# A change to a kernel

A Trainium2 kernel in raw Bass. Each change is traced through the code before it is run; then its result is given, and at the end why.

## The inputs

From the reference program:

~~~python
kernel_name = 'mk_adaln_d1_jaxref_r8_39fba8'
_drawn_inputs = setup_inputs
def setup_inputs(seed: int=0):
    np.random.seed(seed)
    _w = jnp.asarray
    def _L0_attn_setup():
        import jax, jax.numpy as jnp
        import numpy as np
        N_HEADS = 16
        def _alibi_causal_mask(T, n_heads, dtype):
            slopes = (1.0 / jnp.power(2.0, jnp.arange(1, n_heads + 1, dtype=dtype)))[:, None, None]
            idx = jnp.arange(T)
            rel = (idx[None, :] - idx[:, None]).astype(dtype)
            alibi = jnp.tril(rel)
            causal = jnp.where(idx[None, :] > idx[:, None], -jnp.inf, 0.0).astype(dtype)
            return (alibi + causal)[None, :, :] * slopes
        key = jax.random.key(seed)
        ks = jax.random.split(key, 5)
        B, T, C = (2, 256, 128)
        scale = 0.02
        return {'x': jax.random.normal(ks[0], (B, T, C), dtype=jnp.float32), 'W_attn': jax.random.normal(ks[1], (C, 3 * C), dtype=jnp.float32) * scale, 'b_attn': jax.random.normal(ks[2], (3 * C,), dtype=jnp.float32) * scale, 'W_proj': jax.random.normal(ks[3], (C, C), dtype=jnp.float32) * scale, 'b_proj': jax.random.normal(ks[4], (C,), dtype=jnp.float32) * scale}
    _L0_attn_in = _L0_attn_setup()
    def _L0_ffn_setup():
        import jax, jax.numpy as jnp
        import numpy as np
        B, S, D, F_DIM, E, TOPK = (2, 128, 128, 512, 8, 2)
        key = jax.random.key(seed)
        k0, k1, k2, k3 = jax.random.split(key, 4)
        hidden_states = jax.random.normal(k0, (B, S, D), dtype=jnp.float32)
        router_w = jax.random.normal(k1, (E, D), dtype=jnp.float32) * 0.02
        w1 = jax.random.normal(k2, (E, F_DIM, D), dtype=jnp.float32) * 0.02
        w2 = jax.random.normal(k3, (E, D, F_DIM), dtype=jnp.float32) * 0.02
        expert_scale = jnp.ones((E,), dtype=jnp.float32)
        return {'hidden_states': hidden_states, 'router_w': router_w, 'w1': w1, 'w2': w2, 'expert_scale': expert_scale}
    _L0_ffn_in = _L0_ffn_setup()
    _L0_c = _w((lambda *s: np.random.randn(*s).astype(np.float32) * 0.05)(1, 128))
    _L0_wmod = _w((lambda *s: np.random.randn(*s).astype(np.float32) * 0.05)(128, 6 * 128) * 128 ** (-0.5))
    _d = {'L0_attn_x': _L0_attn_in['x'], 'L0_attn_W_attn': _L0_attn_in['W_attn'], 'L0_attn_b_attn': _L0_attn_in['b_attn'], 'L0_attn_W_proj': _L0_attn_in['W_proj'], 'L0_attn_b_proj': _L0_attn_in['b_proj'], 'L0_ffn_router_w': _L0_ffn_in['router_w'], 'L0_ffn_w1': _L0_ffn_in['w1'], 'L0_ffn_w2': _L0_ffn_in['w2'], 'L0_ffn_expert_scale': _L0_ffn_in['expert_scale'], 'L0_c': _L0_c, 'L0_wmod': _L0_wmod}
    _x0 = _d['L0_attn_x']
    _d['L0_attn_x'] = jax.random.normal(jax.random.fold_in(jax.random.key(seed), 1), (1, 2048, 128), dtype=_x0.dtype)
    del _x0
    return _d
def setup_inputs(seed=0):
    import zlib
    import numpy as np
    out = dict(_drawn_inputs(seed))
    spreads = {'L0_ffn_expert_scale': (1.0, 0.6)}
    factors = {'L0_attn_W_attn': 8.0,
     'L0_attn_b_attn': 8.0,
     'L0_attn_W_proj': 8.0,
     'L0_attn_b_proj': 8.0,
     'L0_ffn_router_w': 7.208,
     'L0_ffn_w1': 6.346,
     'L0_ffn_w2': 6.311,
     'L0_c': 5.332,
     'L0_wmod': 5.65}
    for name, (base, spread) in spreads.items():
        noise = np.random.default_rng([zlib.crc32(name.encode()), seed]).standard_normal(out[name].shape)
        drawn = base * np.exp(spread * noise) if base else spread * noise
        out[name] = jnp.asarray(drawn.astype(out[name].dtype))
    for name, factor in factors.items():
        out[name] = (out[name] * factor).astype(out[name].dtype)
    return out
~~~

## The kernel

This version passes the check below. Parts that the changes do not touch are left out, as marked.

~~~python
from contextlib import ExitStack
import numpy as np
import concourse.bass as bass
from concourse import mybir
T, C, H, D = 2048, 128, 16, 8
P = 128
NT = T // P
CW = 512
NC_ = T // CW
TPC = CW // P
HG = 4
G = H // HG
# ... lines 13 to 16 left out
PAIRS = HG // 2
HALF = P // 2
PRODUCTS = 6
# ... lines 20 to 22 left out
STEPS = [(j, kbs) for j in range(NC_) for kbs in [[kb] for kb in range(TPC * j)] + [[TPC * j], [TPC * j + 1, TPC * j + 3], [TPC * j + 2]]]
NSTEP = len(STEPS)
START = [[s[0] for s in STEPS].index(j) for j in range(NC_)] + [NSTEP]
# ... lines 26 to 28 left out
NTASK = len(TASKS)
# ... lines 30 to 44 left out
    for piece in (parts[:len(parts) // 2], parts[len(parts) // 2:]):
        joined = []
        for kb, a, c0, c1 in piece:
# ... lines 48 to 57 left out
def plan(first):
# ... lines 59 to 64 left out
    for p in range(NSTEP):
        row = []
# ... lines 67 to 75 left out
def turns(p, first, last):
    found = []
    for u in range(2 * NC_ if not last else NC_):
        settled = TSTART[u % NC_ + 1] + NTASK * (u // NC_) + (SETTLE0 if first and u < NC_ else SETTLE)
        if first and u == 0:
            at = -1
        elif settled <= (0 if first else LEAD):
            continue
        else:
            steps = [q for q in range(NSTEP) if PLAN[first][q][-1] >= settled]
# ... lines 86 to 91 left out
SUMS_OUT, SUMS_IN, INVERT, INVERSE_OUT, INVERSE_IN = 4, 6, 7, 9, 11
SCALE_AT = [13, 14, 20, 21]
# ... lines 94 to 105 stand in the diff
NTILES = [TOPK * (n1 - n0) + E - 1 for n0, n1 in PARTS]
MOST = max(NTILES)
BASE = [sum(NTILES[:k]) for k in range(NPART + 1)]
TILES = BASE[NPART]
TILE_PART = [k for k in range(NPART) for _ in range(NTILES[k])]
# ... lines 111 to 115 left out
LATE_ROUTE = {10: 0, 12: 1, 13: 2, 14: 3, 15: 4, 21: 5}
LATE_EXP = {11: 0, 16: 1}
# ... lines 118 to 121 left out
def take(e, s, n):
    e.wait_ge(s, n)
    e.sem_inc(s, -n)
class Own:
    def __init__(self, e, s):
        self.e, self.s, self.n = e, s, 0
    def inc(self, ins):
        self.n += 1
        ins.then_inc(self.s, 1)
        return self.n
    def wait(self, n=None):
        self.e.wait_ge(self.s, self.n if n is None else n)
    def reset(self):
        self.wait()
        self.e.sem_inc(self.s, -self.n)
        self.n = 0
def build(nc, a):
# ... lines 139 to 141 left out
    with ExitStack() as ctx:
        def sb(name, shape, dt=fp32):
            return ctx.enter_context(nc.sbuf_tensor(name, shape, dt))
# ... lines 145 to 147 left out
        def sem(name):
            return ctx.enter_context(nc.semaphore(name))
# ... lines 150 to 185 left out
        aug0 = sb("aug0", [P, 2, PAIRS, T], bf16)
        aug1 = sb("aug1", [P, 2, PAIRS, T], bf16)
        q_aug, k_aug = ([x[:, k, :, :] for x in (aug0, aug1)] for k in range(2))
        part = sb("part", [P, 2, TPC * HG, NC_])
        nmax = sb("nmax", [P, 2, TPC, HG])
        nres = sb("nres", [P, 2, TPC, HG])
        nmp = sb("nmp", [P, 2, TPC, HG, 3], bf16)
# ... lines 193 to 197 left out
        rows = sb("rows", [3 * HG, 2, CW], bf16)
        tick = sb("tick", [P, 32])
        pause = sb("pause", [P, PAUSE])
# ... lines 201 to 207 stand in the diff
        mine3 = sb("mine3", [P, 1])
        lmax = sb("lmax", [P, NT])
# ... lines 210 to 242 left out
        yfin = raw[:, :, :].rearrange("p a t -> p (a t)").rearrange("p (n k c) -> p n k c", k=TOPK, c=C)
        b1 = ctx.enter_context(nc.psum_tensor("b1", [P, RING1, CW], fp32))
        b2 = ctx.enter_context(nc.psum_tensor("b2", [P, RING2, CW], fp32))
# ... lines 246 to 251 stand in the diff
        k_dram = nc.dram_tensor("k_scratch", (P, PRODUCTS, T), bf16, kind="Internal").ap()
        x_in = [sem(f"x_in{c}") for c in range(NC_)]
        c_in, wmod_in, w_in, mask_in, late_in = sem("c_in"), sem("wmod_in"), sem("w_in"), sem("mask_in"), sem("late_in")
        res_s, piece2_s = sem("res_s"), sem("piece2_s")
        modc_s, bqk_s, gate_ps = sem("modc_s"), sem("bqk_s"), sem("gate_ps")
        dve_s, act_s, pool_s = sem("dve_self"), sem("act_self"), sem("pool_self")
        dve_g, pool_g = sem("dve_group"), sem("pool_group")
        y3_s, proj_in, bias_s = sem("y3_s"), sem("proj_in"), sem("bias_s")
        silu_c, silbc_s, mod_ps, gate_s = sem("silu_c"), sem("silbc_s"), sem("mod_ps"), sem("gate_s")
        var_s, rstd_s, xn_s, xT_ps, hT_s = sem("var_s"), sem("rstd_s"), sem("xn_s"), sem("xT_ps"), sem("hT_s")
        qk_ps, v_ps, q32_s, v_s, piece_s = sem("qk_ps"), sem("v_ps"), sem("q32_s"), sem("v_s"), sem("piece_s")
        piece_out = [sem(f"piece_out{c}") for c in range(NC_)]
        aug0_in = [sem(f"aug0_in{c}") for c in range(NC_)]
        aug_in, aug_free, const_in = sem("aug_in"), sem("aug_free"), [sem("const_in0"), sem("const_in1")]
        s1_ready, s1_free = sem("s1_ready"), sem("s1_free")
        nmax_s, nmp_s = sem("nmax_s"), sem("nmp_s")
        s2_ready, exp_done = sem("s2_ready"), sem("exp_done")
        rows_s, rows_in = sem("rows_s"), [sem("rows_in0"), sem("rows_in1")]
        pv_done, yT_s, yn_s = sem("pv_done"), sem("yT_s"), sem("yn_s")
        v_used, v_ready = sem("v_used"), sem("v_ready")
# ... lines 272 to 277 stand in the diff
        both_s, count_ps, place_s, sent_in = sem("both_s"), sem("count_ps"), sem("place_s"), [sem(f"sent_in{k}") for k in range(NPART)]
        xt_in, w1s_in = [sem(f"xt_in{k}") for k in range(ROWS_DEEP)], [sem(f"w1s_in{k}") for k in range(DEEP)]
        w2s_s, tT_ps, tT_s, up_ps, silu_s, down_ps, yt_s = (sem(n) for n in ("w2s_s", "tT_ps", "tT_s", "up_ps", "silu_s", "down_ps", "yt_s"))
        y_out = [sem(f"y_out{k}") for k in range(OUT_DEEP)]
        y_in = [sem(f"y_in{n}") for n in range(NT)]
        joined = sem("joined")
        lg_ps, lg_s, pe_s, d_s, ed_s = sem("lg_ps"), sem("lg_s"), sem("pe_s"), sem("d_s"), sem("ed_s")
        stored = sem("stored")
# ... lines 286 to 296 stand in the diff
            for half in range(2):
                rows_ = slice(HALF * half + ALIBI0, HALF * half + MAX0)
                for k, aug in enumerate((q_aug, k_aug)):
                    src = a["alibi"][k].rearrange("r (g b s) t -> g s r b t", b=PAIRS, s=2)
                    e.dma_start(aug[buf][rows_, :, :], src[g, half]).then_inc(done, 16)
        def send_rows(e, u, buf, halves=(0, 1)):
            t0 = (u % NC_) * CW
            for half in halves:
                for b in range(PAIRS):
                    row, n = HALF * half + MAX0, 3 * (PAIRS * half + b)
                    e.dma_start(q_aug[buf][row:row + 3, b, t0:t0 + CW], rows[n:n + 3, u % 2, :]).then_inc(rows_in[u % 2], 16)
        def unit_y(j):
# ... lines 309 to 314 stand in the diff
            return first and u < NC_
        @block.sync
        def _(sp):
            loads = [(x_sb[:, TPC * c:TPC * (c + 1), :], x_v[:, TPC * c:TPC * (c + 1), :], x_in[c]) for c in range(NC_)]
            loads[1:1] = [(ident[:, :], a["ident"], w_in), (wqkv[:, :], a["wqkv"], w_in), (bqk[:, :], a["bqk"], w_in),
                          (bv_bc[:, :], a["bv"].to_broadcast([P, C]), w_in)]
            for half in range(2):
                k = slice(HALF * half, HALF * half + HALF)
                for dst, src in ((diag32[k, 0, :, :], a["ident"]), (diag32[k, 1, :, :], a["mask"][:, CW - P:CW]), (maskT[k, :, :], a["maskT"])):
                    loads.append((dst, src.rearrange("(h p) k -> p h k", h=2), mask_in))
            for dst, src, done in loads:
                sp.dma_start(dst, src).then_inc(done, 16)
            def constant_rows(k):
                load_alibi(sp, k, k, const_in[k])
                for half in range(2):
                    sp.dma_start(k_aug[k][HALF * half + MAX0:HALF * half + ROWS2, :, :], a["ones3"][:, 0:PAIRS, :]).then_inc(const_in[k], 16)
            constant_rows(0)
            for c in range(NC_ + 1):
                if c < NC_:
# ... lines 334 to 336 left out
                    sp.dma_start(q_dram[:, 0:3, t], q_p[:, 0:1, :].to_broadcast([P, 3, CW])).then_inc(piece_out[c], 16)
                    sp.dma_start(q_dram[:, 3:5, t], q_p[:, 1:2, :].to_broadcast([P, 2, CW])).then_inc(piece_out[c], 16)
                    sp.dma_start(q_dram[:, 5:6, t], q_p[:, 2:3, :]).then_inc(piece_out[c], 16)
                    sp.dma_start(k_dram[:, 0:3, t], k_p).then_inc(piece_out[c], 16)
                    sp.dma_start(k_dram[:, 3:5, t], k_p[:, 0:2, :]).then_inc(piece_out[c], 16)
                    sp.dma_start(k_dram[:, 5:6, t], k_p[:, 0:1, :]).then_inc(piece_out[c], 16)
                if c:
                    sp.wait_ge(piece_out[c - 1], 6 * 16)
                    load_stack(sp, 0, 0, c - 1, c, aug0_in[c - 1])
            def group(g, first, last):
                for p in range(-1, NSTEP):
                    if first and p == 0:
                        constant_rows(1)
# ... lines 350 to 359 stand in the diff
                        rows_of = slot_dram.rearrange("(p q) c -> p (q c)", q=TILES)
                        for q0 in range(0, TILES, NT):
                            q1 = min(q0 + NT, TILES)
                            sp.dma_start(rows_of[:, q0 * C:q1 * C], slots[:, 0:q1 - q0, :].rearrange("p n c -> p (n c)")).then_inc(blank_out, 16)
                    if g and p == SUMS_OUT:
# ... lines 365 to 376 stand in the diff
                            sp.wait_ge(tables_s, 1)
                        else:
                            sp.wait_ge(yn_s, NC_ * (g - 1))
# ... lines 380 to 385 stand in the diff
            group(0, True, False)
            for h in range(HG):
                for g in range(G):
                    row = 32 * h + D * g
                    sp.dma_start(wproj[row:row + D, :], a["wproj"][32 * h:32 * h + D, g, :]).then_inc(proj_in, 16)
            sp.dma_start(bproj[:, :], a["wproj"][D:D + 1, 0, :].to_broadcast([P, C])).then_inc(proj_in, 16)
# ... lines 392 to 395 left out
            def load_tile(j):
                k, x, part_ = j % DEEP, j % ROWS_DEEP, TILE_PART[j]
                if j == BASE[part_]:
                    sp.wait_ge(place_s, part_ + 1)
# ... lines 400 to 403 left out
                if j == BASE[part_]:
                    sp.wait_ge(sent_in[part_], 16 * TOPK * (PARTS[part_][1] - PARTS[part_][0]))
# ... lines 406 to 411 left out
            def store_output(n0, n1):
                sp.wait_ge(joined, n1)
                sp.dma_start(o_v[:, n0:n1, :], x_sb[:, n0:n1, :]).then_inc(stored, 16)
# ... lines 415 to 427 left out
        def _(pe):
# ... lines 429 to 435 left out
            def turn_tokens(tokens, c, out, done):
                for i in range(TPC):
                    last = nc.tensor.transpose(out[:, i * P:(i + 1) * P], tokens[:, TPC * c + i, :], ident[:, :])
                last.then_inc(done, 1)
# ... lines 440 to 470 left out
            def project(c, i):
                if i == 0:
                    pe.wait_ge(y3_s, c + 1)
# ... lines 474 to 485 left out
            def logits(c):
                pe.wait_ge(hT_s, NC_ + c + 1)
                pe.wait_ge(late_in, 5 * 16)
                if 0 < c < NC_ - 1:
                    pe.wait_ge(lraw_s, c)
                for i in range(TPC):
                    t = (TPC * c + i) * P
# ... lines 493 to 499 stand in the diff
                mm(out[:, 0:n_b * E], lowerb[:, :], both[:, n0:n1, :], start=True, stop=False, skip_group_check=True)
                for i in range(n_b):
                    later = [P, n_b - i, E]
                    last = mm(out[:, (i + 1) * E:(n_b + 1) * E], full[:, :], both[:, n0 + i:n0 + i + 1, :].to_broadcast(later),
# ... lines 504 to 507 left out
            def group(g, first, last):
                n_task = [0]
                at = [0 if first else LEAD]
                def mask_out(pair, at_, table, cols):
                    for h, (c0, c1) in enumerate(cols):
                        for half in range(2):
# ... lines 514 to 516 left out
                def pass1(upto):
                    while at[0] < upto:
                        k = at[0]
                        j, c, rs, b = TASKS[k % NTASK]
                        buf = (g + k // NTASK) % 2
# ... lines 522 to 563 left out
                def value_products(p, b):
                    g_, q = (g, p - 1) if p else (g - 1, NSTEP - 1)
                    j, kbs = STEPS[q]
                    if b == 0:
                        pe.wait_ge(exp_done, HG * (NSTEP * g_ + q + 1))
                        if kbs[0] == 0 and (g_ or j):
                            pe.wait_ge(yT_s, NC_ * g_ + j)
# ... lines 571 to 579 left out
                def scores(p, b):
                    j, kbs = STEPS[p]
                    for half in range(2):
                        wait_slot(half)
                    pair = [b2[:, (len(freed) + half) % RING2, :] for half in range(2)]
                    at_ = 0
                    for kb in kbs:
                        w = width(j, kb)
                        done = []
# ... lines 589 to 592 left out
                        if kb >= TPC * j:
                            done = [mask_out(pair, at_, maskT, ((0, HALF), (0, P)))]
                        at_ += w
                    done[-1].then_inc(s2_ready, 2)
# ... lines 597 to 599 left out
                def step(p):
# ... lines 601 to 605 left out
                    if p < NSTEP:
                        j, kbs = STEPS[p]
                        for b in range(PAIRS):
# ... lines 609 to 614 left out
                            elif (p or g) and b == 0:
                                for half in range(PAIRS):
                                    value_products(p, half)
                                if p == 0 and not last:
                                    pe.sem_inc(aug_free, 1)
                            if last and p in PROJECT:
                                if p == min(PROJECT) and b == 0:
                                    assert at[0] == NTASK
                                    pe.wait_ge(s1_free, n_task[0] + SLOTS)
                                for half in range(2):
                                    project(PROJECT[p], 2 * b + half)
                        for u in turns(p, first, last):
                            turn(u)
# ... lines 628 to 635 stand in the diff
                        for b in range(PAIRS):
                            value_products(p, b)
                for p in range(NSTEP + 1):
                    step(p)
                pe.sem_inc(s1_free, -n_task[0])
            pe.sem_inc(aug_free, 1)
# ... lines 642 to 659 left out
                last.then_inc(up_ps, 1)
            def down(j):
# ... lines 662 to 667 stand in the diff
                    last = mm(b1[:, 2 + j % 2, 0:C], hst[:, j % 2, f, :], w2s[:, k, f, :], start=(f == 0), stop=(f == FC - 1))
# ... lines 669 to 675 stand in the diff
                    turn_tile(j + 1)
                up(j)
# ... lines 678 to 684 left out
                if j == LATE_LOGITS:
                    logits(NC_ - 1)
                if j == LATE_COUNT:
                    count(NPART - 1)
            down(TILES - 1)
        @block.vector
        def _(dve):
            own = Own(dve, dve_s)
            own.inc(nc.vector.memset(ones[:, :], 1.0))
            def statistics(c, setup=False):
                if setup:
                    dve.wait_ge(x_in[c], 16)
                n0, n1 = TPC * c, TPC * (c + 1)
                for n in range(n0, n1):
                    own.inc(nc.vector.bn_stats(stats[:, n, :], x_sb[:, n, :]))
                own.wait()
# ... lines 701 to 703 left out
            def scale_tokens(c):
                dve.wait_ge(rstd_s, NC_ + c + 1)
                if c == 0:
                    dve.wait_ge(blank_out, BLANKS)
                for n in range(TPC * c, TPC * (c + 1)):
                    last = nc.vector.tensor_scalar(slots[:, n, :], x_sb[:, n, :], mv[:, n, 0:1], rstd[:, n:n + 1], ALU.subtract, ALU.mult)
                last.then_inc(xn_s, 1)
# ... lines 711 to 713 left out
            nc.vector.tensor_scalar(silbc[:, :], ones[:, :], sil[:, 0:1], None, ALU.mult).then_inc(silbc_s, 1)
# ... lines 715 to 718 left out
            nc.vector.tensor_scalar(bqk[:, 0:1], bqk[:, 0:1], D ** -0.5, None, ALU.mult).then_inc(bqk_s, 1)
            statistics(2, True)
            statistics(3, True)
            def biased_values(c):
                dve.wait_ge(v_ps, c + 1)
                nc.vector.tensor_tensor(v_all[:, TPC * c:TPC * (c + 1), :], b1[:, 2, :].rearrange("p (b c) -> p b c", b=TPC),
                                        bv_bc[:, None, :].to_broadcast([P, TPC, C]), ALU.add).then_inc(v_s, 1)
            def gates():
# ... lines 727 to 730 left out
                own.wait()
                own.inc(nc.vector.tensor_tensor(gabs[:, :, :], g_ps, gabs[:, :, :], ALU.max))
                own.wait()
                own.inc(nc.vector.tensor_scalar(gabs[:, :, :], gabs[:, :, :], 0.25, None, ALU.max))
                own.wait()
                nc.vector.scalar_tensor_tensor(gate[:, :, :], gsgn[:, :, :], -1.0, gabs[:, :, :], ALU.add, ALU.mult).then_inc(gate_s, 1)
# ... lines 737 to 752 left out
            def scale_sums(j):
                y = raw_y(G - 1, j)
                dve.wait_ge(yT_s, NC_ * (G - 1) + j + 1)
                mine.inc(nc.vector.transpose(yB[j], y))
                mine.wait()
                mine.inc(nc.vector.reciprocal(rl[:, j, :], yB[j][:, :, 0]))
                mine.wait()
                mine.inc(nc.vector.transpose(yB[j], rl[:, j, :].unsqueeze(2).to_broadcast([P, CW // 32, 32])))
                mine.wait()
                mine.inc(nc.vector.scalar_tensor_tensor(y, y, mine3[:, 0:1], yB[j].rearrange("p b q -> p (b q)"), ALU.mult, ALU.mult))
            def add_sums(j):
                mine.wait()
                dve.wait_ge(yn_s, NC_ * (G - 2) + j + 1)
                nc.vector.tensor_tensor(unit_y(j), unit_y(j), raw_y(G - 1, j), ALU.add).then_inc(y3_s, 1)
            mine = Own(dve, dve_g)
            def group(g, first, last):
                n_task, at = 0, 0 if first else LEAD
                for p in range(-1, NSTEP + 1):
# ... lines 771 to 783 stand in the diff
                        n_task += 1
                        dve.wait_ge(s1_ready, n_task)
# ... lines 786 to 793 left out
                        if k + 1 == TSTART[j + 1]:
                            mine.inc(nc.vector.memset(tick[:, 0:1], 0.0))
                            mine.wait()
# ... lines 797 to 802 left out
            def step(ins):
                own.inc(ins)
                own.wait()
            def residual(c):
# ... lines 807 to 810 left out
                V.tensor_tensor(xc, o, xc, ALU.add).then_inc(x2_s, 1)
                dve.wait_ge(x2_s, c + 1)
                statistics(c)
            def keep_logits(c):
                dve.wait_ge(lg_ps, c + 1)
# ... lines 816 to 827 stand in the diff
                    dve.wait_ge(pe_s, k + 1)
                    step(V.tensor_reduce(psm[:, n], pr[:, n, :], AX.X, ALU.add))
                    step(V.reciprocal(psm[:, n], psm[:, n]))
                    step(V.tensor_tensor(pr[:, n, :], pr[:, n, :], psm[:, n].unsqueeze(2).to_broadcast(wide), ALU.mult))
                if part == 2:
                    each = [P, NH, E, E]
                    mine_e = pr[:, n, :].unsqueeze(3).to_broadcast(each)
                    other_e = pr[:, n, :].unsqueeze(2).to_broadcast(each)
                    own.inc(V.tensor_tensor(gt[:, n, :, :], other_e, mine_e, ALU.is_gt))
                    step(V.tensor_tensor(eq[:, n, :, :], other_e, mine_e, ALU.is_equal))
                if part == 3:
                    each = [P, NH, E, E]
                    step(V.tensor_tensor(eq[:, n, :, :], eq[:, n, :, :], tri8[:, None, :, :].to_broadcast(each), ALU.mult))
                    step(V.tensor_tensor(gt[:, n, :, :], gt[:, n, :, :], eq[:, n, :, :], ALU.add))
                    step(V.tensor_reduce(rank[:, n, :], gt[:, n, :, :], AX.X, ALU.add))
                if part == 4:
                    for b in range(TOPK):
                        step(V.tensor_scalar(hot[:, b, n, :], rank[:, n, :], float(b), None, ALU.is_equal))
                    V.tensor_tensor(both[:, n, :], hot[:, 0, n, :], hot[:, 1, n, :], ALU.add).then_inc(both_s, 1)
                    for b in range(TOPK):
                        step(V.tensor_tensor(lg[:, n, :], hot[:, b, n, :], pr[:, n, :], ALU.mult))
                        step(V.tensor_reduce(ptop[:, b, n], lg[:, n, :], AX.X, ALU.add))
                    V.tensor_tensor(wtop[:, 0, n], ptop[:, 1, n], ptop[:, 0, n], ALU.subtract).then_inc(d_s, 1)
                if part == 5:
                    dve.wait_ge(ed_s, k + 1)
                    step(V.tensor_scalar(psm[:, n], wtop[:, 1, n], 1.0, None, ALU.add))
                    step(V.reciprocal(wtop[:, 0, n], psm[:, n]))
                    step(V.tensor_tensor(wtop[:, 1, n], wtop[:, 1, n], wtop[:, 0, n], ALU.mult))
                    for b in range(TOPK):
                        step(V.tensor_tensor(lg[:, n, :], hot[:, b, n, :], scale_bc[:, None, :].to_broadcast(wide), ALU.mult))
                        step(V.tensor_reduce(ptop[:, b, n], lg[:, n, :], AX.X, ALU.add))
                        own.inc(V.tensor_tensor(weight[:, b, n], ptop[:, b, n], wtop[:, b, n], ALU.mult))
            def place(k, piece):
                n0, n1 = PARTS[k]
# ... lines 862 to 878 left out
                if piece == 2:
# ... lines 880 to 884 left out
                    V.tensor_copy(spots[:, :, n], spot_f[:, :, 0:n_b]).then_inc(place_s, 1)
# ... lines 886 to 896 left out
            def stage(j):
                part_ = TILE_PART[j]
                if j == BASE[part_]:
                    dve.wait_ge(place_s, part_ + 1)
# ... lines 901 to 905 left out
            def keep(j):
# ... lines 907 to 910 left out
                V.tensor_tensor(yt[:, k, :], b1[:, 2 + j % 2, 0:C], gate[:, 1, :], ALU.mult).then_inc(yt_s, 1)
            def join(n):
                dve.wait_ge(y_in[n], 16 * TOPK)
# ... lines 914 to 940 stand in the diff
                if j:
                    keep(j - 1)
# ... lines 943 to 946 left out
                if j == LATE_TOKENS:
                    scale_tokens(NC_ - 1)
# ... lines 949 to 955 stand in the diff
                    join(JOIN_AT[j])
            keep(TILES - 1)
# ... lines 958 to 960 left out
        def _(act):
            for dst, src, done in ((ccol[:, :], a["ccol"], c_in), (wmod[:, :], a["wmod"], wmod_in)):
                act.dma_start(dst, src).then_inc(done, 16)
# ... lines 964 to 971 left out
            def scale_tokens(c):
                act.wait_ge(rstd_s, c + 1)
                for n in range(TPC * c, TPC * (c + 1)):
                    last = nc.scalar.activation(xn[:, n, :], x_sb[:, n, :], ACT.Identity, bias=nmr[:, n:n + 1], scale=rstd[:, n:n + 1])
                last.then_inc(xn_s, 1)
# ... lines 977 to 981 left out
            for c in range(NC_):
                for n in range(2):
# ... lines 984 to 988 left out
                    for dst in (q32[:, n, :], pieces[:, c % 2, n, 0, :]):
                        last = nc.scalar.activation(dst, b1[:, n, :], ACT.Identity, bias=bqk[:, n:n + 1], scale=D ** -0.5 if n == 0 else 1.0)
# ... lines 991 to 994 left out
                    act.wait_ge(res_s, 2 * c + n + 1)
                    nc.scalar.activation(pieces[:, c % 2, n, 1, :], res[:, n, :], ACT.Copy).then_inc(piece2_s, 1)
# ... lines 997 to 1003 stand in the diff
                else:
                    act.wait_ge(d_s, k + 1)
                    nc.scalar.activation(wtop[:, 1, n], wtop[:, 0, n], ACT.Exp).then_inc(ed_s, 1)
            def copy_values(g, j):
                act.wait_ge(pv_done, NSTEP * g + START[j + 1])
                nc.scalar.activation(raw_y(g, j), pv[:, :], ACT.Copy).then_inc(yT_s, 1)
            def group(g, first, last, n2):
                def turned(u, n2):
                    act.wait_ge(s2_ready, n2)
                    copy = nc.scalar.activation(rows[:, u % 2, :], b2[0:3 * HG, (n2 - 1) % RING2, 0:CW // 2].bitcast(bf16), ACT.Copy)
                    if shared(u, first):
                        own.inc(copy)
                        own.wait()
# ... lines 1017 to 1020 left out
                for u in turns(-1, first, last):
                    n2 += 1
                    turned(u, n2)
                for p in range(NSTEP + 1):
                    if p < NSTEP:
                        w = PASS2[p] // HG
                        if NSTEP * g + p >= 2:
                            act.wait_ge(pv_done, NSTEP * g + p - 1)
# ... lines 1029 to 1034 stand in the diff
                        for u in turns(p, first, last):
                            n2 += 1
# ... lines 1037 to 1044 stand in the diff
            n2 = group(0, True, False, 0)
            n2 = group(1, False, False, n2)
# ... lines 1047 to 1059 left out
            for j in range(TILES):
                if j + 1 < TILES:
                    tile_features(j + 1)
                silu(j)
# ... lines 1064 to 1070 stand in the diff
            norms = [0]
            def deviation(c, setup=False):
                norms[0] += 1
                pool.wait_ge(var_s, norms[0])
                n = slice(TPC * c, TPC * (c + 1))
                own.inc(nc.gpsimd.tensor_scalar(rstd[:, n], mv[:, n, 1], EPS, None, ALU.add))
                own.wait()
                if setup:
                    own.inc(nc.gpsimd.tensor_tensor(rstd[:, n], rstd[:, n], neg_half[:, 0:TPC], ALU.pow))
                    own.wait()
                    own.inc(nc.gpsimd.tensor_tensor(nmr[:, n], rstd[:, n], mv[:, n, 0], ALU.mult))
                    own.wait()
                    nc.gpsimd.tensor_scalar(nmr[:, n], nmr[:, n], -1.0, None, ALU.mult).then_inc(rstd_s, 1)
# ... lines 1084 to 1090 left out
            own.wait()
# ... lines 1092 to 1097 left out
            own.wait()
            own.inc(nc.gpsimd.memset(v_cur[:, :, :, 3 * D:4 * D], 1.0))
            pool.wait_ge(v_s, NC_)
            own.wait()
            def values(q, g):
                b = slice(TPC * q, TPC * (q + 1))
                src = v_all[:, b, ds(g * HG * D, HG * D)].rearrange("p b (h d) -> p b h d", d=D)
                if g == G - 1:
                    own.inc(nc.gpsimd.memset(v_cur[:, b, :, 0:D], 1.0))
                if g:
                    own.inc(nc.gpsimd.memset(v_cur[:, b, :, (g - 1) * D:g * D], 0.0))
                    own.wait()
                nc.gpsimd.tensor_copy(v_cur[:, b, :, g * D:(g + 1) * D], src).then_inc(v_ready, 1)
            for q in range(3):
                values(q, 0)
# ... lines 1113 to 1118 stand in the diff
                nc.gpsimd.memset(tick[:, 6:7], 0.0).then_inc(tables_s, 1)
            def project_weights():
                pool.wait_ge(proj_in, 16 * (HG * G + 1))
                pool.wait_ge(gate_s, 1)
                nc.gpsimd.tensor_tensor(wproj[:, :], wproj[:, :], gate[:, 0, :], ALU.mult).then_inc(wp_s, 1)
                own.inc(nc.gpsimd.tensor_tensor(bproj[:, :], bproj[:, :], gate[:, 0, :], ALU.mult))
                own.wait()
            def add_bias(c):
                xc = x_sb[:, TPC * c:TPC * (c + 1), :]
                nc.gpsimd.tensor_tensor(xc, xc, bproj[:, None, :].to_broadcast([P, TPC, C]), ALU.add).then_inc(bias_s, 1)
            mine = Own(pool, pool_g)
            def cut_maxima(u):
                take(pool, nmax_s, 1)
                k = u % 2
                mine.inc(nc.gpsimd.tensor_copy(nmp[:, k, :, :, 0], nmax[:, k, :, :]))
                mine.wait()
                mine.inc(nc.gpsimd.tensor_tensor(nres[:, k, :, :], nmax[:, k, :, :], nmp[:, k, :, :, 0], ALU.subtract))
                mine.wait()
                mine.inc(nc.gpsimd.tensor_copy(nmp[:, k, :, :, 1], nres[:, k, :, :]))
                mine.wait()
                nc.gpsimd.tensor_tensor(nmp[:, k, :, :, 2], nres[:, k, :, :], nmp[:, k, :, :, 1], ALU.subtract).then_inc(nmp_s, 1)
            def scale_values(g, j):
                y, scaled = unit_y(j), raw_y(g, j)
                if g == 0:
                    nc.gpsimd.tensor_tensor(y, scaled, inverse[:, j * CW:(j + 1) * CW], ALU.mult).then_inc(yn_s, 1)
                    return
# ... lines 1145 to 1150 stand in the diff
            def send(k, n):
                for b in range(TOPK):
                    space_out()
                    nc.gpsimd.indirect_dma_start(slot_dram, bass.IndirectOffsetOnAxis(ap=spots[:, b, n:n + 1], axis=0), slots[:, n, :], None).then_inc(sent_in[k], 16)
            def send_part(k):
                n0, n1 = PARTS[k]
                pool.wait_ge(xn_s, NC_ + n1 // TPC)
                pool.wait_ge(blank_out, BLANKS)
                pool.wait_ge(place_s, k + 1)
                for n in range(n0, n1):
                    if k == 1 and n == n0 + SEND_BREAK // TOPK:
# ... lines 1162 to 1171 left out
            def group(g, first, last):
                for p in range(-1, NSTEP + 1):
# ... lines 1174 to 1178 left out
                    if g == 1:
                        if p == TABLES_AT:
                            tables()
                        if p in EMPTY_AT:
                            n = slice(TPC * EMPTY_AT.index(p), TPC * (EMPTY_AT.index(p) + 1))
                            own.inc(nc.gpsimd.memset(slots[:, n, :], 0.0))
                        if p == EMPTY_AT[-1]:
                            own.wait()
# ... lines 1187 to 1189 left out
                        if p in BIAS_AT:
                            add_bias(BIAS_AT.index(p))
                    for j in range(NC_ if g else 0):
                        if p == SCALE_AT[j]:
# ... lines 1194 to 1199 stand in the diff
                            values(q, g + 1)
                mine.reset()
# ... lines 1202 to 1204 left out
            group(G - 1, False, True)
# ... lines 1206 to 1258 left out
~~~

## The check

Each version is built for the chip and then run in the instruction-level simulator with its race detector on. The run must end, and the outputs must be finite and agree with the reference within bounds. A version can fail by a data race, a semaphore race, a deadlock, NaN or inf, wrong values, a read of memory that it has not written, or a refusal by the build. The simulator fills memory that was never written with NaN and refuses most reads of bytes that still belong to an earlier tile. The race detector takes semaphore waits and drains, with what follows from them, as order. Queue order serves between TensorE's matmuls and transposes, except in the row-tile case below; on another engine it does not order a compute instruction's write after an earlier compute instruction's read, whatever the distance. It also counts as data races, when nothing orders them, two engines on one PSUM bank and 32-partition quadrant, reads included; two matmuls from different row tiles of one tiling mode into one bank and quadrant; and two Pool instructions in which different Q7 cores both read or both write the same 16 partitions, the cores being counted from each operand's start partition. A wait on an engine's compute instruction covers its earlier compute instructions. Most reads of SBUF or PSUM bytes last written under another tensor's name are refused, padding included.

## Change 1, to the kernel above

~~~diff
--- before.py
+++ after.py
@@ -94,12 +94,14 @@
 TABLES_AT, EMPTY_AT, BLANK_AT = 5, [6, 7, 8, 9], 11
 BLANKS = 16 * -(-(TOPK * NT + 3 * (E - 1)) // NT)
 BIAS_AT = [28, 30, 32, 34]
-SCALED_AT, ADDED_AT = {5: 0, 12: 1}, {14: 0, 15: 1}
-PROJECT = {17: 0, 18: 1, 24: 2}
-TURN = {20: 0, 21: 1, 29: 2}
-LOGITS = {22: [0], 23: [1], 30: [2]}
-ROUTE_EXP = {23: (0, 0), 26: (0, 1), 31: (1, 0), 34: (1, 1)}
-COUNT = {25: 0, 34: 1}
+STACK_AT = {True: [START[1], START[1] + 2, START[1] + 4, START[1] + 6], False: [0, 2, 4, 6]}
+LAST_OUT, LAST_IN, LAST_INVERT, LAST_BACK, LAST_INVERSE = [4, 11], [6, 13], [INVERT, 14], [9, 15], [11, 16]
+LAST_SCALE = {14: 0, 18: 1}
+PROJECT = {16: 0, 19: 1, 24: 2}
+TURN = {19: 0, 22: 1, 28: 2}
+LOGITS = {21: 0, 23: 1, 29: 2}
+ROUTE_EXP = {(22, 4): (0, 0), (24, 4): (1, 0), (27, 4): (0, 1), (30, 2): (2, 0), (31, 4): (1, 1), (35, 4): (2, 1)}
+COUNT = {25: 0, 33: 1}
 PARTS = [(0, TPC), (TPC, 3 * TPC), (3 * TPC, NT)]
 NPART = len(PARTS)
 PART_OF = [k for k, (n0, n1) in enumerate(PARTS) for n in range(n0, n1)]
@@ -201,7 +203,8 @@
         yB = [x[:, k, :].rearrange("p (b q) -> p b q", q=32) for x in (res, q32) for k in range(2)]
         late = pieces[:, :, :, :, :].rearrange("p a b c t -> p (a b c t)").bitcast(fp32)
         rl = sb("rl", [P, 4, CW // 32])
-        sums = sb("sums", [P, T // 32])
+        sums = sb("sums", [P, T // 32 + 2 * CW // 32])
+        last_inverse = sb("last_inverse", [P, 2 * CW])
         inverse = sb("inverse", [P, T])
         raw = sb("raw", [P, 2, T])
         yn = sb("yn", [P, T])
@@ -246,6 +249,8 @@
         pv = ctx.enter_context(nc.psum_tensor("pv", [P, CW], fp32))
         q_dram = nc.dram_tensor("q_scratch", (P, PRODUCTS, T), bf16, kind="Internal").ap()
         sums_dram = nc.dram_tensor("sums_scratch", (HG, T), fp32, kind="Internal").ap()
+        last_sums = nc.dram_tensor("last_sums", (2, HG, CW), fp32, kind="Internal").ap()
+        last_back = nc.dram_tensor("last_back", (2, HG, CW), fp32, kind="Internal").ap()
         inverse_dram = nc.dram_tensor("inverse_scratch", (HG, T), fp32, kind="Internal").ap()
         slot_dram = nc.dram_tensor("slot_scratch", (TILES * P, C), fp32, kind="Internal").ap()
         y_dram = nc.dram_tensor("y_scratch", (TILES * P, C), fp32, kind="Internal").ap()
@@ -272,6 +277,7 @@
         masks_s = sem("masks_s")
         wp_s = sem("wp_s")
         sums_out, sums_in, invert_s, inverse_out, inverse_in = (sem(n) for n in ("sums_out", "sums_in", "invert_s", "inverse_out", "inverse_in"))
+        last_out, last_in, last_s, last_back_out, last_inverse_in = (sem(n) for n in ("last_out", "last_in", "last_s", "last_back_out", "last_inverse_in"))
         pj_ps, x2_s = sem("pj_ps"), sem("x2_s")
         lraw_s = sem("lraw_s")
         tables_s, empty_s, blank_out = sem("tables_s"), sem("empty_s"), sem("blank_out")
@@ -286,11 +292,12 @@
         x_v = a["x"].rearrange("(n p) c -> p n c", p=P)
         o_v = a["out"].rearrange("(n p) c -> p n c", p=P)
         block = ctx.enter_context(nc.Block())
-        def load_stack(e, g, buf, c0, c1, done):
+        def load_stack(e, g, buf, c0, c1, done, pieces_=range(4)):
             t0, t1 = c0 * CW, c1 * CW
-            for half in range(2):
+            for piece in pieces_:
+                half = piece // 2
                 rows_ = slice(HALF * half, HALF * half + ALIBI0)
-                for aug, dram in ((q_aug, q_dram), (k_aug, k_dram)):
+                for aug, dram in [((q_aug, q_dram), (k_aug, k_dram))[piece % 2]]:
                     src = dram.rearrange("(g b s d) p t -> g s (d p) b t", b=PAIRS, s=2, d=D)
                     e.dma_start(aug[buf][rows_, :, t0:t1], src[g, half, :, :, t0:t1]).then_inc(done, 16)
         def load_alibi(e, g, buf, done):
@@ -309,6 +316,8 @@
             return yn[:, j * CW:(j + 1) * CW]
         def raw_y(g, j):
             return raw[:, g % 2, j * CW:(j + 1) * CW]
+        def last_part(q):
+            return sums[:, T // 32 + q * CW // 32:T // 32 + (q + 1) * CW // 32]
         def tile_outs(j):
             return [(k, 16 * len(range(k, j, OUT_DEEP))) for k in range(OUT_DEEP) if j > k]
         def shared(u, first):
@@ -350,10 +359,14 @@
                         for dst, src in ((rwT[:, :], a["rwT"]), (tri8[:, :, :], a["tri8"]), (scale_bc[:, :], a["scale"].to_broadcast([P, E])),
                                          (lower[:, :], a["mask"][:, CW - P:CW])):
                             sp.dma_start(dst, src).then_inc(late_in, 16)
-                    if p == (START[1] if first else 0) and not last:
-                        take(sp, aug_free, 1)
-                        load_stack(sp, g + 1, (g + 1) % 2, 0, NC_, aug_in)
-                        if not first:
+                    if p in STACK_AT[first] and not last:
+                        piece = STACK_AT[first].index(p)
+                        if piece == 0:
+                            take(sp, aug_free, 1)
+                        else:
+                            sp.wait_ge(exp_done, HG * (NSTEP * g + p))
+                        load_stack(sp, g + 1, (g + 1) % 2, 0, NC_, aug_in, [piece])
+                        if piece == 3 and not first:
                             load_alibi(sp, g + 1, (g + 1) % 2, aug_in)
                     if g == 1 and p == BLANK_AT:
                         sp.wait_ge(empty_s, 1)
@@ -365,12 +378,25 @@
                         sp.wait_ge(yT_s, NC_ * g)
                         for h in range(HG):
                             sp.dma_start(sums_dram[h:h + 1, :], raw[32 * h + 3 * D:32 * h + 3 * D + 1, (g - 1) % 2, :]).then_inc(sums_out, 16)
+                    if last and p in LAST_OUT:
+                        q = LAST_OUT.index(p)
+                        sp.wait_ge(yT_s, NC_ * g + q + 1)
+                        for h in range(HG):
+                            sp.dma_start(last_sums[q, h:h + 1, :], raw[32 * h:32 * h + 1, g % 2, q * CW:(q + 1) * CW]).then_inc(last_out, 16)
+                    if last and p in LAST_IN:
+                        q = LAST_IN.index(p)
+                        sp.wait_ge(last_out, 16 * HG * (q + 1))
+                        sp.dma_start(last_part(q), last_sums[q].rearrange("h (p t) -> (h p) t", t=CW // 32)).then_inc(last_in, 16)
                     if g and p == SUMS_IN:
                         sp.wait_ge(sums_out, 16 * HG * g)
-                        sp.dma_start(sums[:, :], sums_dram.rearrange("h (p t) -> (h p) t", t=T // 32)).then_inc(sums_in, 16)
+                        sp.dma_start(sums[:, 0:T // 32], sums_dram.rearrange("h (p t) -> (h p) t", t=T // 32)).then_inc(sums_in, 16)
                     if g and p == INVERSE_OUT:
                         sp.wait_ge(invert_s, g)
-                        sp.dma_start(inverse_dram.rearrange("h (p t) -> (h p) t", t=T // 32), sums[:, :]).then_inc(inverse_out, 16)
+                        sp.dma_start(inverse_dram.rearrange("h (p t) -> (h p) t", t=T // 32), sums[:, 0:T // 32]).then_inc(inverse_out, 16)
+                    if last and p in LAST_BACK:
+                        q = LAST_BACK.index(p)
+                        sp.wait_ge(last_s, q + 1)
+                        sp.dma_start(last_back[q].rearrange("h (p t) -> (h p) t", t=CW // 32), last_part(q)).then_inc(last_back_out, 16)
                     if g and p == INVERSE_IN:
                         sp.wait_ge(inverse_out, 16 * g)
                         if g == 1:
@@ -380,6 +406,12 @@
                         for h in range(HG):
                             row = 32 * h + D * (g - 1)
                             sp.dma_start(inverse[row:row + D, :], inverse_dram[h:h + 1, :].to_broadcast([D, T])).then_inc(inverse_in, 16)
+                    if last and p in LAST_INVERSE:
+                        q = LAST_INVERSE.index(p)
+                        sp.wait_ge(last_back_out, 16 * (q + 1))
+                        for h in range(HG):
+                            row = 32 * h + D * g
+                            sp.dma_start(last_inverse[row:row + D, q * CW:(q + 1) * CW], last_back[q, h:h + 1, :].to_broadcast([D, CW])).then_inc(last_inverse_in, 16)
                     for u in turns(p, first, last):
                         take(sp, rows_s, 1)
                         send_rows(sp, u, (g + u // NC_) % 2, (0,) if shared(u, first) else (0, 1))
@@ -493,7 +525,7 @@
                     last = mm(banks(c)[2][:, i * E:(i + 1) * E], hT[:, t:t + P], rwT[:, :], start=True, stop=True)
                 last.then_inc(lg_ps, 1)
             def count(k):
-                pe.wait_ge(both_s, k + 1)
+                pe.wait_ge(both_s, PARTS[k][1] // TPC)
                 out = b1[:, 3, :] if k < NPART - 1 else b2[:, 2, :]
                 n0, n1 = PARTS[k]
                 n_b = n1 - n0
@@ -628,8 +660,8 @@
                     if last:
                         if p in TURN:
                             turn_late(TURN[p])
-                        for c in LOGITS.get(p, []):
-                            logits(c)
+                        if p in LOGITS:
+                            logits(LOGITS[p])
                         if p in COUNT:
                             count(COUNT[p])
                     if last and p == NSTEP:
@@ -662,6 +694,8 @@
                 k = j % DEEP
                 pe.wait_ge(w2s_s, j + 1)
                 pe.wait_ge(silu_s, j + 1)
+                if j == 1:
+                    pe.wait_ge(place_s, 2)
                 if j >= 2:
                     pe.wait_ge(yt_s, j - 1)
                 for f in range(FC):
@@ -669,7 +703,7 @@
                 last.then_inc(down_ps, 1)
             pe.wait_ge(hT_s, 2 * NC_ - 1)
             pe.wait_ge(lraw_s, NC_ - 1)
-            pe.wait_ge(place_s, 2)
+            pe.wait_ge(place_s, 1)
             turn_tile(0)
             for j in range(TILES):
                 if j + 1 < TILES:
@@ -771,13 +805,13 @@
                     upto = PLAN[first][p][-1] if 0 <= p < NSTEP else 0
                     if last:
                         upto = min(upto, NTASK)
-                        if p in SCALED_AT:
-                            scale_sums(SCALED_AT[p])
-                        if p in ADDED_AT:
-                            add_sums(ADDED_AT[p])
                     if g and p == INVERT:
                         dve.wait_ge(sums_in, 16 * g)
-                        nc.vector.reciprocal(sums[:, :], sums[:, :]).then_inc(invert_s, 1)
+                        nc.vector.reciprocal(sums[:, 0:T // 32], sums[:, 0:T // 32]).then_inc(invert_s, 1)
+                    if last and p in LAST_INVERT:
+                        q = LAST_INVERT.index(p)
+                        dve.wait_ge(last_in, 16 * (q + 1))
+                        nc.vector.reciprocal(last_part(q), last_part(q)).then_inc(last_s, 1)
                     while at < upto:
                         k = at % NTASK
                         j, c, rs, b = TASKS[k]
@@ -816,12 +850,11 @@
                 o = (pv[:, :] if c == NC_ - 1 else b1[:, 2, c * TPC * E:])[:, 0:TPC * E].rearrange("p (n e) -> p n e", e=E)
                 V.tensor_copy(lraw[:, TPC * c:TPC * (c + 1), :], o).then_inc(lraw_s, 1)
             def route(k, part):
-                n0, n1 = PARTS[k]
-                NH = n1 - n0
-                n = slice(n0, n1)
+                NH = TPC
+                n = slice(TPC * k, TPC * (k + 1))
                 wide = [P, NH, E]
                 if part == 0:
-                    dve.wait_ge(lraw_s, n1 // TPC)
+                    dve.wait_ge(lraw_s, k + 1)
                     step(V.tensor_reduce(lmax[:, n], lraw[:, n, :], AX.X, ALU.max))
                     V.tensor_tensor(lg[:, n, :], lraw[:, n, :], lmax[:, n].unsqueeze(2).to_broadcast(wide), ALU.subtract).then_inc(lg_s, 1)
                 if part == 1:
@@ -914,27 +947,31 @@
                 step(V.scalar_tensor_tensor(x_sb[:, n, :], yfin[:, n, 0, :], weight[:, 0, n:n + 1], x_sb[:, n, :], ALU.mult, ALU.add))
                 V.scalar_tensor_tensor(x_sb[:, n, :], yfin[:, n, 1, :], weight[:, 1, n:n + 1], x_sb[:, n, :], ALU.mult, ALU.add).then_inc(joined, 1)
             residual(0)
+            scale_tokens(0)
             residual(1)
-            scale_tokens(0)
             scale_tokens(1)
+            keep_logits(0)
+            route(0, 0)
             scale_sums(2)
             add_sums(2)
-            keep_logits(0)
-            route(0, 0)
             keep_logits(1)
+            route(1, 0)
             for k in range(1, 5):
                 route(0, k)
             residual(2)
             place_part(0)
             scale_tokens(2)
-            route(0, 5)
+            for k in range(1, 5):
+                route(1, k)
+            keep_logits(2)
+            route(2, 0)
             for j in range(DEEP - 1):
                 stage(j)
-            keep_logits(2)
-            for k in range(5):
-                route(1, k)
+            for k in range(1, 5):
+                route(2, k)
             place_part(1)
-            route(1, 5)
+            for c in range(3):
+                route(c, 5)
             scale_sums(NC_ - 1)
             add_sums(NC_ - 1)
             for j in range(TILES):
@@ -949,7 +986,7 @@
                 if j == LATE_KEEP:
                     keep_logits(NC_ - 1)
                 if j in LATE_ROUTE:
-                    route(NPART - 1, LATE_ROUTE[j])
+                    route(NC_ - 1, LATE_ROUTE[j])
                 if j in LATE_PLACE:
                     place(NPART - 1, LATE_PLACE[j])
                 if j in JOIN_AT:
@@ -997,7 +1034,7 @@
                 if c + 2 < NC_:
                     scale_tokens(c + 2)
             def route_exp(k, b):
-                n = slice(*PARTS[k])
+                n = slice(TPC * k, TPC * (k + 1))
                 if b == 0:
                     act.wait_ge(lg_s, k + 1)
                     nc.scalar.activation(pr[:, n, :], lg[:, n, :], ACT.Exp).then_inc(pe_s, 1)
@@ -1029,6 +1066,8 @@
                         for hh in range(HG):
                             if p in START and (p or g) and hh == HG // 2:
                                 copy_values(*((g, START.index(p) - 1) if p else (g - 1, NC_ - 1)))
+                            if last and (p, hh) in ROUTE_EXP:
+                                route_exp(*ROUTE_EXP[p, hh])
                             n2 += 1
                             act.wait_ge(s2_ready, n2)
                             nc.scalar.activation(probs[:, p % 2, hh, 0:w], b2[:, (n2 - 1) % RING2, 0:w], ACT.Exp).then_inc(exp_done, 1)
@@ -1037,8 +1076,8 @@
                             turned(u, n2)
                     if last and p in TURN:
                         features(TURN[p], 1)
-                    if last and p in ROUTE_EXP:
-                        route_exp(*ROUTE_EXP[p])
+                    if last and (p, HG) in ROUTE_EXP:
+                        route_exp(*ROUTE_EXP[p, HG])
                 if last:
                     copy_values(g, NC_ - 1)
                 return n2
@@ -1064,7 +1103,7 @@
                 if j == LATE_TURN:
                     features(NC_ - 1, 1)
                 if j in LATE_EXP:
-                    route_exp(NPART - 1, LATE_EXP[j])
+                    route_exp(NC_ - 1, LATE_EXP[j])
         @block.gpsimd
         def _(pool):
             own = Own(pool, pool_s)
@@ -1113,6 +1152,7 @@
             def tables():
                 own.inc(nc.gpsimd.memset(full[:, :], 1.0))
                 own.inc(nc.gpsimd.memset(inverse[:, :], 0.0))
+                own.inc(nc.gpsimd.memset(last_inverse[:, :], 0.0))
                 own.inc(nc.gpsimd.iota(steps128[:, :, :], [[0, E], [P, E]], base=0, channel_multiplier=0, allow_small_or_imprecise_dtypes=True))
                 own.inc(nc.gpsimd.iota(count_to[:, :], [[1, MOST]], base=0, channel_multiplier=0, allow_small_or_imprecise_dtypes=True))
                 own.wait()
@@ -1145,6 +1185,13 @@
                 own.inc(nc.gpsimd.tensor_tensor(scaled, scaled, inverse[:, j * CW:(j + 1) * CW], ALU.mult))
                 own.wait()
                 nc.gpsimd.tensor_tensor(y, y, scaled, ALU.add).then_inc(yn_s, 1)
+            def scale_last(q):
+                pool.wait_ge(last_inverse_in, 16 * HG * (q + 1))
+                pool.wait_ge(yT_s, NC_ * (G - 1) + q + 1)
+                y, scaled = unit_y(q), raw_y(G - 1, q)
+                own.inc(nc.gpsimd.tensor_tensor(scaled, scaled, last_inverse[:, q * CW:(q + 1) * CW], ALU.mult))
+                own.wait()
+                nc.gpsimd.tensor_tensor(y, y, scaled, ALU.add).then_inc(y3_s, 1)
             def space_out():
                 own.inc(nc.gpsimd.memset(pause[:, :], 0.0))
                 own.wait()
@@ -1194,6 +1241,8 @@
                             if j == 0:
                                 pool.wait_ge(inverse_in, 16 * HG * g)
                             scale_values(g - 1, j)
+                    if last and p in LAST_SCALE:
+                        scale_last(LAST_SCALE[p])
                     for q in range(3):
                         if p == START[3] + TPC * (q + 1) + 1 and not last:
                             take(pool, v_used, 1)
~~~

### Trace

1. Hunks in order.
- Schedule tables: `STACK_AT`, the `LAST_*` tables, new `PROJECT`, `TURN`, `LOGITS`, `ROUTE_EXP`, `COUNT`.
- SBUF: `sums` grows from 64 to 96 columns; `last_inverse` [P, 1024] is new.
- DRAM `last_sums` and `last_back`, with five semaphores `last_*`.
- `load_stack` takes `pieces_`; sync issues one piece per listed step, paced by `exp_done`.
- Sync gains four `last` stages; the old `sums` DMAs are narrowed to 0:64.
- PE: `count` waits on `both_s` by chunk; the `place_s` 2 wait moves to `down(1)`.
- DVE: `scale_sums`/`add_sums` for chunks 0 and 1 are removed, two reciprocals are added, routing goes by chunk, and the tail is reordered.
- ACT: `route_exp` goes by chunk, some of it mid-step.
- Pool: memset of `last_inverse`, and `scale_last` at p=14 and p=18.

2. Step numbers. The four units have 3, 7, 11 and 15 steps, so START = [0, 3, 10, 21, 36] and NSTEP = 36. `STACK_AT[True]` = [3, 5, 7, 9].

3. Stack pieces. Piece 0 takes `aug_free`; pieces 1 to 3 wait `exp_done >= 4*(36g+p)`. In group 0, p=9 means 36, the exponentials of steps 0 to 8. Each piece adds 16 to `aug_in`, four in all as before, in the order half 0 q, half 0 k, half 1 q, half 1 k. Could PE need `aug_in` before step 8? Next-group tasks have k >= NTASK; the PLAN lines are left out. Nothing printed points to a cycle.

4. Sums of the last group. For g=3, `values` sets `v_cur[..., 0:D]` to 1.0 and puts data in 24:32, so the sum is in row 32h. Sync reads that row after `yT_s >= 12+q+1`. The copies run on ACT at p=3 and p=10; sync reads at p=4 and p=11. Four DMAs give `last_out` 64, then 128. `last_sums[q]` is [4, 512], which becomes [128, 16]; `last_part(q)` is columns 64:80 or 80:96. Shapes agree.

5. Reuse of the counting semaphores by q=0 and q=1.
- `last_out`: sync waits 64 at p=6, then issues q=1 at p=11. Ordered.
- `last_in`: DVE waits 16, then raises `last_s`; sync waits `last_s` 1 at p=9 before the q=1 load at p=13. Ordered.
- `last_back_out`: sync waits 16 at p=11 and issues q=1 at p=15. Ordered.
- `last_inverse_in`: sync issues four DMAs at p=11 and four more at p=16. The waiter is Pool, `pool.wait_ge(last_inverse_in, 16 * HG * (q + 1))`, 64 at p=14 and 128 at p=18.

6. Does anything hold sync at p=16 until Pool has passed its wait for 64? Sync's own waits for q=1 are `last_back_out >= 32`, from `last_s` 2 (DVE at p=14), from `last_in` 32, from `last_out` 128, from `yT_s` 14 (ACT at p=10). None comes from Pool's p=14 wait or from completion of q=0's `last_inverse` DMAs. `y3_s` goes from Pool to PE, and sync does not wait on it.

7. The only other link is `take(sp, rows_s, 1)` at turns: rows come from ACT, from PE, from Pool's `cut_maxima`. A turn at p=14 or 15 whose cut follows `scale_last(0)` would order it. The turn of unit 3 needs PLAN >= NTASK + SETTLE, while `assert at[0] == NTASK` is met at step 16, so p=16 or later looks likely; there the `LAST_INVERSE` code precedes the turn loop. The exact PLAN is left out. The Trainium skill's DMA page warns that when two DMAs in flight share a semaphore, the later one's engine completions can fill the earlier wait. Here 64 can be made of mixed increments from q=0 and q=1. The old `inverse_in` was protected by `yn_s >= NC_*(g-1)` before reissue; the new stage has no such wait.

8. `scale_last` data. `last_inverse` is zeroed in `tables()`, and sync waited `tables_s` in group 1. Rows 32h+24 to 32h+31 are loaded; other rows multiply by 0. Pool overwrites raw row 32h after sync's DMA read it, through `last_out` and the chain to `last_inverse_in`. The add to `yn` follows `scale_values(2, q)` at p=13 or 14, and `own.wait()` after the multiply covers that earlier Pool write. All operands are in SBUF. Closed.

9. `y3_s` now has two incrementing engines. Pool gives 1 and 2. DVE's `add_sums(2)` gives 3, after `residual(1)`, whose input is `project(1)`, which waits for 2. The wait line inside `residual` is left out, but the residual reads that product. Closes on that dependency.

10. Tail cycles. ACT waits `lg_s` 1 at the end of step 22; DVE gives it from `logits(0)` at PE step 21. ACT waits `lg_s` 2 at step 24 and DVE gives it after `logits(1)` at step 23. `project(2)` at step 24 needs `add_sums(2)`, which depends on `keep_logits(0)` and `yT_s` 15 only. `count(0)` at 25 needs `route(0, 4)`, whose `pe_s` 1 came at step 22. ACT's wait at (30, 2) needs `route(2, 0)`, from PE's logits at step 29, for which exponentials up to the first of step 29 suffice. `count(1)` waits `both_s` 12//4 = 3, raised by `route(2, 4)`, whose `pe_s` 3 came at (30, 2). ACT at (35, 4) waits `d_s` 3, from the same `route(2, 4)`. No cycle.

11. PSUM. `count(1)` rewrites `b1[:, 3]` after `both_s` 3, which follows `place_part(0)` on DVE. `down(0)` writes bank 2, whose logits were read by `lraw_s` 3; `down(1)` writes bank 3 and waits `place_s` 2. DVE now runs `scale_tokens(0)` before `residual(1)`, so `turn_late(0)` at 19 may run before `project(1)`'s result is read. Whether they share a bank rests on `banks(c)`, which is left out.

12. Routing by chunk. The late calls use chunk 3: `lraw_s` 4, `lg_s` 4, `d_s` 4, `ed_s` 4, and `count(2)` waits 16//4 = 4. Each earlier chunk raises these once, in order 0, 1, 2. `route(c, 5)` waits `ed_s` c+1 with ACT order (0,1), (1,1), (2,1). Closed.

13. Weighing. Data paths, shapes and counts hold. The one fault met on printed lines is `last_inverse_in`: Pool's wait for 64 can be met by q=1 increments that no printed wait orders after it. It is avoided only if an unseen turn at step 14 or 15 links Pool to sync. The forecast is a semaphore race.

Verdict before the run: it fails with a semaphore race (chance of passing: 39 in 100).

### Result

The version failed with a semaphore race.

~~~text
SemaphoreRace: SP (I-339) increments semaphore 173:last_inverse_in from 64 to 80 and is not ordered after Pool (I-11660)'s wait for it >= 64, which can be met by SP (I-330) (incremented it to 16), SP (I-331) (incremented it to 32), SP (I-332) (incremented it to 48), SP (I-333) (incremented it to 64) and also by SP (I-331) (incremented it to 32), SP (I-332) (incremented it to 48), SP (I-333) (incremented it to 64) and this update: on hardware the wait may pass after either.
~~~

## Trying a fix

Step 7 of the trace found this fault: SP I-330 to I-333 are the q=0 loads, I-339 the first q=1 load, and Pool I-11660 the wait for 64 in `scale_last(0)`. Sync needs Pool's `y3_s` increment before it issues q=1.

~~~diff
--- before.py
+++ after.py
@@ -410,4 +410,6 @@
                         q = LAST_INVERSE.index(p)
                         sp.wait_ge(last_back_out, 16 * (q + 1))
+                        if q:
+                            sp.wait_ge(y3_s, q)
                         for h in range(HG):
                             row = 32 * h + D * g
~~~

Pool raises `y3_s` to 1 only after its wait for 64, so every q=1 load is then ordered after that wait. Pool's second `y3_s` increment needs those loads, and DVE's third follows `project(1)`, so the new wait is counted cleanly. A deadlock would need Pool's step 14 to depend on sync's step 16; no printed line does this, but the turn plan is left out. A hidden PSUM race in the reordered tail remains possible. Chance of passing: 75 in 100.

The patched version passed the check.

The pass confirms that `sp.wait_ge(y3_s, q)` orders the q=1 loads after Pool's wait and brings no deadlock in the simulator; the patched version was not run on a chip. It cures the fault with more order than needed: sync at step 16, and its later DMAs, also wait for chunk 0's multiply and add. The cause's "Sync needs Pool's `y3_s` increment" is too strong: a semaphore per q, like `const_in`, is another mend, and so is a wait by sync itself for `last_inverse_in` at 64 before the q=1 loads.

## Why change 1 failed

The Trainium skill's DMA page gives the rule: completion is not FIFO per issuing engine, and two DMAs in flight on one semaphore can fill an earlier wait together. A chip could therefore multiply by rows of `last_inverse` that have not landed (not run). Before the change, chunks 0 and 1 were scaled by DVE's `scale_sums`, which used no DMA, and the loads on `inverse_in` were spaced by `sp.wait_ge(yn_s, NC_ * (g - 1))`.

The trace in hindsight. The forecast was right. Steps 5 to 7 decided it, and they hold: one semaphore, two thresholds, and no printed wait that shows sync, before its q=1 loads at step 16, that Pool has passed its wait for 64. One clause is false: step 10 says `add_sums(2)` depends on `keep_logits(0)` and `yT_s` 15 only, but the printed code also has it wait for `yn_s` 11, which Pool's `scale_values(2, 2)` raises at p=20; the patched version passes, so no deadlock comes of it. Step 7 left open whether a turn at step 14 or 15 orders the pair through `rows_s`; its PLAN lines are left out, and the message settles that nothing orders it. Steps 3 and 11 also rested on left-out lines (PLAN, `banks(c)`). The patched version adds only one wait on sync and passes, so for the simulator no deadlock or bank race showed there.

To carry over. When a change issues a second batch of DMAs on a counting semaphore, find the wait that orders the second batch either after the consumer's wait for the first batch or after all the increments of the first batch; without one, add such a wait or give each batch its own semaphore.
